# A change to a kernel

A Trainium2 kernel in Tile for eight cores. Each change is traced through the code before it is run; then its result is given, and at the end why.

## The inputs

From the reference program:

~~~python
kernel_name = 'mk_xattn_ffn_d1_seqx_r2_861f9f'
~~~

The reference program's inputs, by name, type and shape, before any split over the cores:

~~~text
x: bfloat16 [2, 2048, 512]
ctx_1024: bfloat16 [2, 77, 512]
L0_xattn_Wq: bfloat16 [512, 512]
L0_xattn_bq: bfloat16 [512]
L0_xattn_Wk: bfloat16 [512, 512]
L0_xattn_bk: bfloat16 [512]
L0_xattn_Wv: bfloat16 [512, 512]
L0_xattn_bv: bfloat16 [512]
L0_xattn_Wo: bfloat16 [512, 512]
L0_xattn_bo: bfloat16 [512]
L0_ffn_w_gate: bfloat16 [1408, 512]
L0_ffn_w_up: bfloat16 [1408, 512]
L0_ffn_w_down: bfloat16 [512, 1408]
~~~

## The kernel

This version passes the check below.

~~~python
import numpy as np
import ml_dtypes
import concourse.bass as bass
from concourse import mybir
from concourse.libnrt import get_dma_mask_from_physical, logical_to_physical_core_id
BF = mybir.dt.bfloat16
F32 = mybir.dt.float32
F16 = mybir.dt.float16
U16 = mybir.dt.uint16
A = mybir.AluOpType
AF = mybir.ActivationFunctionType
X = mybir.AxisListType.X
_ALL = ("core_a", "core_b", "hbm")
GROUP = [list(range(8))]
P = 128
NT = 4
D = 512
S = 77
H = 16
SB = 2.0 ** 14
RND = 1.5 * 2.0 ** 32
EPS = 1e-5
LPOOL = ()
HPOOL = ()
ORDER = """
ta0 ta1 bn0 tac0 bn1 ag0 bn2 sq0 ag1 rc0 bn3 sq1 ct ta2 xl0 ctc ag3 ta3 rc1 ag2 xt0 xl1 sq3 sq2 tac1 rc3 xt1
rc2 xl3 xc0 xl2 xt3 wr0 xc1 xt2 xc3 K xc2 ex wr1 Q3 xb1 ws0 kc ws1 wi0 Q0 xb2 qc3 wi1 wm0 xb3 W wm1 qc0 wc1 wm2
xb0 S3 vc Q2 wR0 mx32 wc0 mx30 Q1 qc2 wQ1 mx31 wm3 S0 qc1 wQ0 wR1 mx33 wQ2 S1 mx03 mx01 wt1 mx13 mx00 mt3 wt0
wtc1 mx10 mx02 mc3 wtc0 mx12 E3 mx11 wQ3 S2 X31 X33 mx23 mt0 mx22 X32 mt1 mx20 X30 wd mx21 mc1 mc0 V30 wdc V31
nr30 E1 nm30 nr31 nm31 mt2 X12 o3 mc2 X13 E2 oc3 X10 O3 X11 X21 X22 E0 X20 lb3 xr3 la3 X23 lv3 V10 lp3 X03 V11
nr10 V20 X02 nm10 V21 ln3 nr11 X00 nr20 nm11 X01 nr21 nm20 o1 xn3 nm21 V00 V01 oc1 nr00 o2 La3 si O1 nm00 Lb3
nr01 Lc3 nm01 oc2 Ld3 o0 Le3 xr1 O2 lb1 oc0 Lf3 la1 lv1 lp1 l3 xr2 lb2 O0 lc3 ln1 la2 lv2 xn1 lp2 G320 La1 xr0
G300 lb0 sg32 Lb1 G311 ln2 la0 Lc1 sg30 lv0 Ld1 xn2 lp0 G301 Le1 Lf1 G331 ln0 gm30 xn0 La2 l1 G321 lc1 La0 G330
Lb2 gm32 Lc2 G121 Lb0 sg33 Ld2 Lc0 G111 Le2 Ld0 G101 gm33 Le0 Ha31 G120 G131 Lf0 sg12 Hb31 Lf2 G100 Hc31 gm12
G110 Hd31 sg10 He31 G130 gm10 sg11 Hf31 l0 sg13 l2 gm11 G310 lc0 gm13 lc2 Ha10 G031 sg31 Ha11 G200 G210 gm31
sg20 Hb11 Hb10 Ha30 G230 sg21 G221 Hc10 sg23 Hb30 Hc11 G020 Hd10 Hd11 G201 He10 sg02 Hc30 G211 He11 Hd30 G001
Hf11 gm21 G021 gm20 He30 G220 Ha20 G000 gm02 sg22 Hf30 G231 sg00 Hb20 gm22 h31 Hc20 gm23 h30 hc31 Hd20 G010
Ha21 hc30 G030 sg01 gm00 D301 He20 sg03 Hb21 Hf10 G011 Hc21 Hf20 h11 gm01 h10 hc11 Hd21 h20 Ha00 D300 hc10 D310
gm03 hc20 Hb00 He21 D10 Hc00 Ha01 Hf21 D20 Hd00 Hb01 yo30 Hc01 h21 He00 Hd01 D11 hc21 Hf00 He01 Hf01 h00 yo1
D21 hc00 h01 yo2 D00 hc01 D01 D311 yo0 yo31
"""
def input_shard_spec():
    rows = (_ALL, None)
    blk = (("core_b", "hbm"), "core_a")
    return {
        "x": ("core_a", ("core_b", "hbm"), None),
        "ctx_1024": ("core_a", None, None),
        "L0_xattn_Wq": blk,
        "L0_xattn_Wk": blk,
        "L0_xattn_Wv": blk,
        "L0_xattn_Wo": blk,
        "L0_ffn_w_gate": rows,
        "L0_ffn_w_up": rows,
        "L0_ffn_w_down": rows,
    }
def kernel(tc, ins, outs):
    nc = tc.nc
    v, act, pe, pool = nc.vector, nc.scalar, nc.tensor, nc.gpsimd
    out = outs[0]
    x = ins["x"]
    cst_np = np.zeros((P, 128 + 4 * S + 32), np.float32)
    cst_np[:, 0:128] = np.eye(P)
    for g in range(4):
        for m in range(4):
            cst_np[32 * g + m, 128 + m * S:128 + (m + 1) * S] = -1.0
        cst_np[32 * g:32 * g + 32, 128 + 4 * S:] = np.eye(32)
    tri = np.where(np.arange(S)[None, :] > np.arange(P)[:, None], -1e30, 0.0)
    mask_np = np.zeros((8, P, 4, S), np.float32)
    for r in (0, 4):
        mask_np[r, :, 0, :] = tri
        for g in range(4):
            for c in range(3):
                mask_np[r, 32 * g:32 * g + 32, 1 + c, :] = tri[32 * c:32 * c + 32]
    cst_d = nc.inline_tensor(cst_np.astype(ml_dtypes.bfloat16), name="cst_c")
    mask_d = nc.inline_tensor(mask_np.reshape(8, P, 4 * S).astype(ml_dtypes.bfloat16), name="mask_c")
    from contextlib import ExitStack
    with ExitStack() as st:
        cp = st.enter_context(tc.sbuf_pool(name="const", bufs=1))
        bank = st.enter_context(tc.psum_pool(name="bank", bufs=8))
        def bankt():
            return bank.tile([P, 512], F32, name="bankt")
        mmt = bankt
        def trt():
            return bankt()[:].bitcast(BF)
        cst = cp.tile([P, 128 + 4 * S + 32], BF, name="cst")
        ident = cst[:, 0:128]
        negsel = cst[:, 128:128 + 4 * S].rearrange("p (m s) -> p m s", m=4)
        id32 = cst[:, 128 + 4 * S:]
        xt = cp.tile([P, NT, D], BF, name="xt")
        wa = cp.tile([P, 4, 256], BF, name="wa")
        ctx = cp.tile([S, D], BF, name="ctx")
        bqk = cp.tile([8, 128], BF, name="bqk")
        bvb = cp.tile([S, D], BF, name="bvb")
        bob = cp.tile([P, D], BF, name="bob")
        mask = cp.tile([P, 4, S], BF, name="mask")
        w = cp.tile([P, 2240], BF, name="w")
        gu = w[:, 0:1536].rearrange("p (g k) -> p g k", g=3)
        eps = cp.tile([P, 1], F32, name="eps")
        scr = cp.tile([P, 1], F32, name="scr")
        v.memset(eps[:], EPS)
        wg, wu, wd = ins["L0_ffn_w_gate"], ins["L0_ffn_w_up"], ins["L0_ffn_w_down"]
        act.dma_start(out=wa[:, 0, :], in_=ins["L0_xattn_Wq"][:, :])
        act.activation(scr[:], eps[:], AF.Sqrt)
        nc.sync.dma_start(out=cst[:], in_=cst_d[:, :])
        nc.sync.dma_start(out=wa[:, 1, :], in_=ins["L0_xattn_Wk"][:, :])
        for t0, t1 in ((0, 1), (1, 2), (2, 4)):
            nc.sync.dma_start(out=xt[:, t0:t1, :], in_=x[0, t0 * P:t1 * P, :].rearrange("(t p) d -> p t d", p=P))
        nc.sync.dma_start(out=ctx[:], in_=ins["ctx_1024"][0])
        for i, b in enumerate(("bq", "bk")):
            nc.sync.dma_start(out=bqk[4 * i:4 * i + 4, :], in_=ins["L0_xattn_" + b][:].rearrange("(m p) -> m p", m=4))
        nc.sync.dma_start(out=wa[:, 2, :], in_=ins["L0_xattn_Wv"][:, :])
        nc.sync.dma_start(out=wa[:, 3, :], in_=ins["L0_xattn_Wo"][:, :])
        pool.memset(w[96:128, 1024:1536], 0.0)
        nc.sync.dma_start(out=gu[:, 0, :], in_=wg[0:128, :])
        nc.sync.dma_start(out=gu[0:48, 1, :], in_=wg[128:176, :])
        nc.sync.dma_start(out=gu[48:128, 1, :], in_=wu[0:80, :])
        nc.sync.dma_start(out=gu[0:96, 2, :], in_=wu[80:176, :])
        pid = nc.sync.partition_id()
        nc.sync.dma_start(out=mask[:].rearrange("p c s -> p (c s)"),
                          in_=mask_d[bass.ds(pid, 1), :, :].rearrange("o p s -> (o p) s"))
        nc.sync.dma_start(out=w[0:64, 1536:2240], in_=wd[:, 0:704])
        nc.sync.dma_start(out=w[64:128, 1536:2240], in_=wd[:, 704:1408])
        nc.sync.dma_start(out=bvb[:], in_=ins["L0_xattn_bv"][:].unsqueeze(0).broadcast_to([S, D]))
        nc.sync.dma_start(out=bob[:], in_=ins["L0_xattn_bo"][:].unsqueeze(0).broadcast_to([P, D]))
        mhalf = cp.tile([P, 1], F32, name="mhalf")
        pool.memset(mhalf[:], -0.5)
        vaug = cp.tile([S, H, 33], BF, name="vaug")
        pool.memset(vaug[:, :, 32:33], 1.0)
        mx = cp.tile([P, NT, 4, 32], BF, name="mx")
        pool.memset(mx[:], 0.0)
        eng = mybir.EngineType
        rot = st.enter_context(tc.sbuf_pool(name="rot", bufs=3))
        st.enter_context(tc.manual_schedule(engines={eng.PE, eng.Activation, eng.DVE, eng.Pool}))
        fns = {}
        T = {}
        def step(name):
            def reg(f):
                fns[name] = f
                return f
            return reg
        def gather(pairs):
            with tc.collective(replica_groups=GROUP, shared_outs=[d[:] for d, _ in pairs], sems=len(pairs)) as cc:
                for (dst, src), recv in zip(pairs, cc.sems):
                    inc = cc.remote_dma_broadcast_einops(dst[:], src[:], remote_sem=recv, repeat="R p n -> S p R n")
                    cc.wait_inc(recv, inc, acquire=[dst[:]])
        def transposes(name, src, n=4):
            T[name] = trt()
            for c in range(n):
                pe.transpose(T[name][:, c * 128:(c + 1) * 128], src[:, c * 128:(c + 1) * 128], ident)
        def four(ap):
            return ap[:, 0:512].rearrange("p (c n) -> p c n", c=4)
        slab_a = [cp.tile([P, 512], BF, name=f"slab_a{j}") for j in range(2)]
        wall_a = [cp.tile([P, 8, 512], BF, name=f"wall_a{j}") for j in range(2)]
        @step("ta")
        def _(i):
            if i % 2 == 0:
                T["ta", i // 2] = trt()
            for c in range(2):
                k = (i % 2 * 2 + c) * 128
                pe.transpose(T["ta", i // 2][:, k:k + 128], wa[:, i, c * 128:(c + 1) * 128], ident)
        @step("tac")
        def _(j):
            act.copy(slab_a[j][:], T["ta", j][:, 0:512])
            T["tac", j] = True
            if ("tac", 1 - j) in T:
                gather(list(zip(wall_a, slab_a)))
        def wslice(i, kc, m=None):
            k = (i % 2 * 2 + kc % 2) * 128
            a = kc // 2 * 4
            wall = wall_a[i // 2]
            if m is None:
                return wall[:, a:a + 4, k:k + 128]
            return wall[:, a + m, k:k + 128]
        xlnT = cp.tile([P, 4, D], BF, name="xlnT")
        st1 = cp.tile([P, NT, 6], F32, name="st1")
        mv1 = cp.tile([P, NT, 2], F32, name="mv1")
        sd1 = cp.tile([P, NT], F32, name="sd1")
        rstd1 = cp.tile([P, NT], F32, name="rstd1")
        xln = cp.tile([P, NT, D], BF, name="xln")
        step("bn")(lambda t: v.bn_stats(st1[:, t, :], xt[:, t, :]))
        step("ag")(lambda t: v.bn_aggr(mv1[:, t, :], st1[:, t, :]))
        step("sq")(lambda t: act.activation(sd1[:, t:t + 1], mv1[:, t, 1:2], AF.Sqrt, bias=eps[:]))
        step("rc")(lambda t: v.reciprocal(rstd1[:, t:t + 1], sd1[:, t:t + 1]))
        step("xl")(lambda t: v.tensor_scalar(xln[:, t, :], xt[:, t, :], mv1[:, t, 0:1], rstd1[:, t:t + 1], op0=A.subtract, op1=A.mult))
        step("xt")(lambda t: transposes(("x", t), xln[:, t]))
        step("xc")(lambda t: act.copy(xlnT[:, :, t * 128:(t + 1) * 128], four(T["x", t])))
        ctxT = cp.tile([P, 4, S], BF, name="ctxT")
        bqkT = cp.tile([P, 8], F32, name="bqkT")
        isq = float(1.0 / np.sqrt(32.0))
        @step("ct")
        def _():
            T["c"] = trt()
            for c in range(4):
                pe.transpose(T["c"][:, c * 128:c * 128 + S], ctx[:, c * 128:(c + 1) * 128], ident[0:S, 0:S])
            pe.transpose(T["c"][:, 512:520], bqk[:], ident[0:8, 0:8])
        @step("ctc")
        def _():
            act.copy(ctxT[:], four(T["c"])[:, :, 0:S])
            act.copy(bqkT[:], T["c"][:, 512:520])
        step("ex")(lambda: act.activation(scr[:], eps[:], AF.Exp))
        step("si")(lambda: act.activation(scr[:], eps[:], AF.Silu))
        kT = cp.tile([P, 4, S], BF, name="kT")
        qT = cp.tile([P, 4, D], BF, name="qT")
        @step("K")
        def _():
            ps = T["K"] = mmt()
            for m in range(4):
                for kc in range(4):
                    pe.matmul(ps[:, m * 128:m * 128 + S], wslice(1, kc, m), ctxT[:, kc, :], start=(kc == 0), stop=(kc == 3))
        step("kc")(lambda: v.tensor_tensor(kT[:], T["K"][:].rearrange("p (m s) -> p m s", m=4)[:, :, 0:S],
                                           bqkT[:, 4:8].unsqueeze(2).broadcast_to([P, 4, S]), A.add))
        @step("Q")
        def _(t):
            ps = T["Q", t] = mmt()
            for m in range(4):
                for kc in range(4):
                    pe.matmul(ps[:, m * 128:(m + 1) * 128], wslice(0, kc, m), xlnT[:, kc, t * 128:(t + 1) * 128], start=(kc == 0), stop=(kc == 3))
        @step("qc")
        def _(t):
            for m in range(4):
                act.activation(qT[:, m, t * 128:(t + 1) * 128], T["Q", t][:, m * 128:(m + 1) * 128], AF.Identity, bias=bqkT[:, m:m + 1])
        @step("W")
        def _():
            ps = T["W"] = mmt()
            for kc in range(4):
                pe.matmul(ps[0:S, :], ctxT[:, kc, :], wslice(2, kc), start=(kc == 0), stop=(kc == 3))
        step("vc")(lambda: v.tensor_tensor(vaug[:, :, 0:32], T["W"][0:S, :].rearrange("p (h d) -> p h d", h=H),
                                           bvb[:].rearrange("p (h d) -> p h d", h=H), A.add))
        nb = 140
        wam = cp.tile([P, nb], F32, name="wam")
        wsc = cp.tile([P, nb], BF, name="wsc")
        wsf = cp.tile([P, nb], F32, name="wsf")
        winv = cp.tile([P, nb], F32, name="winv")
        wy = cp.tile([P, 2240], F16, name="wy")
        wq = w
        part = (slice(0, 96), slice(96, 140))
        pcol = (slice(0, 1536), slice(1536, 2240))
        grp = ((0, 32), (32, 32), (64, 32), (96, 44))
        step("wr")(lambda j: v.tensor_reduce(wam[:, part[j]], w[:, pcol[j]].rearrange("p (b j) -> p b j", j=16), axis=X, op=A.max,
                                             apply_absolute_value=True))
        step("ws")(lambda j: v.tensor_scalar(wsf[:, part[j]], wam[:, part[j]], SB / 6.0, 1e-12 * SB, op0=A.mult, op1=A.max))
        step("wc")(lambda j: v.tensor_copy(wsc[:, part[j]], wsf[:, part[j]]))
        step("wi")(lambda j: v.reciprocal(winv[:, part[j]], wsf[:, part[j]]))
        step("wR")(lambda j: v.tensor_scalar(wy[:, pcol[j]].bitcast(U16), wy[:, pcol[j]].bitcast(U16), RND, -RND, op0=A.add, op1=A.add))
        @step("wm")
        def _(g):
            g0, n = grp[g]
            e = slice(g0 * 16, (g0 + n) * 16)
            v.tensor_tensor(wy[:, e].rearrange("p (j b) -> p b j", j=16), w[:, e].rearrange("p (b j) -> p b j", j=16),
                            winv[:, g0:g0 + n].unsqueeze(2).broadcast_to([P, n, 16]), A.mult)
        @step("wQ")
        def _(g):
            g0, n = grp[g]
            e = slice(g0 * 16, (g0 + n) * 16)
            v.tensor_tensor(wq[:, e].rearrange("p (j b) -> p j b", j=16), wy[:, e].rearrange("p (j b) -> p j b", j=16),
                            wsc[:, g0:g0 + n].unsqueeze(1).broadcast_to([P, 16, n]), A.mult)
        slab_g = cp.tile([P, 1408], BF, name="slab_g")
        wall_g = cp.tile([P, 8, 1408], BF, name="wall_g")
        slab_d = cp.tile([P, 704], BF, name="slab_d")
        wall_d = cp.tile([P, 8, 704], BF, name="wall_d")
        @step("wt")
        def _(cpair):
            ps = T["wt", cpair] = trt()
            for ci in range(2):
                c = cpair * 2 + ci
                for g in range(3):
                    n = 128 if g < 2 else 96
                    pe.transpose(ps[:, ci * 352 + g * 128: ci * 352 + g * 128 + n],
                                 wq[0:n, g * 512 + c * 128: g * 512 + (c + 1) * 128], ident[0:n, 0:n])
        @step("wtc")
        def _(cpair):
            act.copy(slab_g[:, cpair * 704:(cpair + 1) * 704], T["wt", cpair][:, 0:704])
            T["wtc", cpair] = True
            if ("wtc", 1 - cpair) in T:
                gather([(wall_g, slab_g)])
        @step("wd")
        def _():
            wdq = wq[:, 1536:2240]
            ps, pt = trt(), trt()
            T["wd"] = ps, pt
            for c in range(5):
                pe.transpose(ps[:, c * 64:(c + 1) * 64], wdq[0:64, c * 128:(c + 1) * 128], ident[0:64, 0:64])
            pe.transpose(ps[0:64, 320:384], wdq[0:64, 640:704], ident[0:64, 0:64])
            pe.transpose(pt[64:128, 0:64], wdq[64:128, 0:64], ident[64:128, 64:128])
            for c in range(5):
                pe.transpose(pt[:, (1 + c) * 64:(2 + c) * 64], wdq[64:128, 64 + c * 128:64 + (c + 1) * 128], ident[64:128, 64:128])
        @step("wdc")
        def _():
            ps, pt = T["wd"]
            act.copy(slab_d[:, 0:320], ps[:, 0:320])
            act.copy(slab_d[0:64, 320:384], ps[0:64, 320:384])
            act.copy(slab_d[64:128, 320:384], pt[64:128, 0:64])
            act.copy(slab_d[:, 384:704], pt[:, 64:384])
            gather([(wall_d, slab_d)])
        mT = cp.tile([P, D], BF, name="mT")
        pT = [cp.tile([S, 4, 4, 128], BF, name=f"pT{t}") for t in range(NT)]
        rbuf = cp.tile([P, NT, 8, D], BF, name="rbuf")
        x2b = cp.tile([P, NT, D], BF, name="x2b")
        xqT = cp.tile([P, NT, 4, 128], BF, name="xqT")
        tok = [slice(t * 128, (t + 1) * 128) for t in range(NT)]
        rg = [slice(32 * g, 32 * g + 32) for g in range(4)]
        def sb(shape, dt, name, t):
            small = int(np.prod(shape[1:])) < 200
            T[name, t] = cp.tile(shape, dt, name=f"{name}_{t}") if small else rot.tile(shape, dt, name=name)
            return T[name, t]
        @step("S")
        def _(t):
            ps = [bankt() for _ in range(4)]
            for g in range(4):
                T["S", t, g] = ps[g]
            if t == 0:
                for g in range(4):
                    pe.matmul(ps[g][:, 0:4 * S], ident, mask[:, 0].unsqueeze(1).broadcast_to([P, 4, S]), start=True, stop=False)
            for m in range(4):
                for g in range(4):
                    pe.matmul(ps[g][:, m * S:(m + 1) * S], qT[rg[g], m, tok[t]], kT[rg[g], m, :], start=(t > 0), stop=(t > 0 or m == 3))
        step("mx")(lambda t, g: v.tensor_reduce(mx[:, t, g, 0:4], T["S", t, g][:, 0:4 * S].rearrange("p (m s) -> p m s", m=4),
                                                axis=X, op=A.max))
        step("mt")(lambda t: transposes(("m", t), mx[:, t].rearrange("p g c -> p (g c)"), 1))
        step("mc")(lambda t: act.copy(mT[:, tok[t]], T["m", t][:, 0:128]))
        @step("E")
        def _(t):
            ps = [bankt() for _ in range(4)]
            for g in range(4):
                T["E", t, g] = ps[g]
            for m in range(4):
                c0 = m * 128
                for g in range(4):
                    pe.matmul(ps[g][0:S, c0:c0 + 128], kT[rg[g], m, :], qT[rg[g], m, tok[t]], start=True, stop=False)
                for g in range(4):
                    pe.matmul(ps[g][0:S, c0:c0 + 128], negsel[rg[g], m, :], mT[rg[g], tok[t]], start=False, stop=(t > 0))
                if t == 0:
                    for c in range(3):
                        for g in range(4):
                            pe.matmul(ps[g][0:S, c0 + 32 * c:c0 + 32 * c + 32], mask[rg[g], 1 + c, :], id32[rg[g], :],
                                      start=False, stop=(c == 2))
        step("X")(lambda t, g: act.activation(pT[t][:, g], T["E", t, g][0:S, :].rearrange("p (m n) -> p m n", m=4), AF.Exp, scale=isq))
        @step("V")
        def _(t, i):
            if i == 0:
                sb([P, D], BF, "ao", t)
                sb([P, H], F32, "rs", t)
            ps = T["V", t, i] = bankt()
            for k in range(8):
                h = 8 * i + k
                pe.matmul(ps[:, k * 33:k * 33 + 33], pT[t][:, h % 4, h // 4, :], vaug[:, h, :], start=True, stop=True)
        def av(t, i):
            return T["V", t, i][:, 0:264].rearrange("p (h e) -> p h e", h=8)
        step("nr")(lambda t, i: v.reciprocal(T["rs", t][:, 8 * i:8 * i + 8], av(t, i)[:, :, 32]))
        step("nm")(lambda t, i: v.tensor_tensor(T["ao", t][:, i * 256:(i + 1) * 256].rearrange("p (h d) -> p h d", h=8), av(t, i)[:, :, 0:32],
                                                T["rs", t][:, 8 * i:8 * i + 8].unsqueeze(2).broadcast_to([P, 8, 32]), A.mult))
        step("o")(lambda t: transposes(("o", t), T["ao", t]))
        step("oc")(lambda t: act.copy(sb([P, 4, 128], BF, "aoT", t)[:], four(T["o", t])))
        xb = cp.tile([P, NT, D], BF, name="xb")
        step("xb")(lambda t: pool.tensor_tensor(xb[:, t, :], xt[:, t, :], bob[:], A.add))
        @step("O")
        def _(t):
            ps = T["O", t] = mmt()
            pe.matmul(ps[:], ident, xb[:, t, :], start=True, stop=False)
            for kc in range(4):
                pe.matmul(ps[:], T["aoT", t][:, kc, :], wslice(3, kc), start=False, stop=(kc == 3))
        step("lb")(lambda t: v.bn_stats(sb([P, 6], F32, "st2", t)[:], T["O", t][:]))
        step("la")(lambda t: v.bn_aggr(sb([P, 2], F32, "mv2", t)[:], T["st2", t][:]))
        step("lv")(lambda t: v.tensor_scalar(sb([P, 1], F32, "ve", t)[:], T["mv2", t][:, 1:2], EPS, None, op0=A.add))
        step("lp")(lambda t: pool.tensor_tensor(sb([P, 1], F32, "rstd2", t)[:], T["ve", t][:], mhalf[:], A.pow))
        step("ln")(lambda t: v.scalar_tensor_tensor(sb([P, 1], F32, "nmr", t)[:], T["mv2", t][:, 0:1], -1.0, T["rstd2", t][:], A.mult, A.mult))
        step("xn")(lambda t: act.activation(sb([P, D], BF, "xn", t)[:].rearrange("p (j b) -> p b j", j=16),
                                            T["O", t][:].rearrange("p (b j) -> p b j", j=16),
                                            AF.Identity, bias=T["nmr", t][:], scale=T["rstd2", t][:]))
        step("xr")(lambda t: act.copy(x2b[:, t, :], T["O", t][:]))
        def jb(ap):
            return ap.rearrange("p (j b) -> p j b", j=16)
        def bc(ap, b):
            return ap.unsqueeze(1).broadcast_to([P, 16, b])
        def q_steps(pref, b, src, on_pool):
            def q0(*k):
                v.tensor_reduce(sb([P, b], F32, pref + "am", k)[:], src(*k)[:].rearrange("p (j b) -> p b j", j=16), axis=X, op=A.max,
                                apply_absolute_value=True)
            def q1(*k):
                v.tensor_scalar(sb([P, b], BF, pref + "sc", k)[:], T[pref + "am", k][:], SB / 6.0, 1e-12 * SB, op0=A.mult, op1=A.max)
            def q2(*k):
                with nc.allow_low_precision(reason="block scale kept in bf16"):
                    v.reciprocal(sb([P, b], BF, pref + "iv", k)[:], T[pref + "sc", k][:])
            def q3(*k):
                v.tensor_tensor(jb(sb([P, 16 * b], F16, pref + "y", k)[:]), jb(src(*k)[:]), bc(T[pref + "iv", k][:], b), A.mult)
            def q4(*k):
                y = T[pref + "y", k][:].bitcast(U16)
                v.tensor_scalar(y, y, RND, -RND, op0=A.add, op1=A.add)
            def q5(*k):
                e = pool if k[0] in on_pool else v
                e.tensor_tensor(jb(sb([P, 16 * b], BF, pref + "q", k)[:]), jb(T[pref + "y", k][:]), bc(T[pref + "sc", k][:], b), A.mult)
            for n, f in enumerate((q0, q1, q2, q3, q4, q5)):
                step(f"{pref}{'abcdef'[n]}")(f)
        q_steps("L", 32, lambda t: T["xn", t], LPOOL)
        step("l")(lambda t: transposes(("l", t), T["Lq", (t,)]))
        step("lc")(lambda t: act.copy(xqT[:, t], four(T["l", t])))
        @step("G")
        def _(t, rp, u):
            if rp % 2 == 0 and u == 0:
                sb([P, 704], BF, "h", (t, rp // 2))
            ps = T["G", t, rp, u] = bankt()
            for kc in range(4):
                pe.matmul(ps[:, 0:352], xqT[:, t, kc, :],
                          wall_g[:, 2 * rp:2 * rp + 2, kc * 352 + u * 176:kc * 352 + (u + 1) * 176],
                          start=(kc == 0), stop=(kc == 3))
        step("sg")(lambda t, rp: act.activation(sb([P, 352], BF, "sg", (t, rp))[:], T["G", t, rp, 0][:, 0:352], AF.Silu))
        @step("gm")
        def _(t, rp):
            b0 = (rp % 2) * 22
            dst = jb(T["h", (t, rp // 2)][:])[:, :, b0:b0 + 22].rearrange("p j b -> p b j")
            v.tensor_tensor(dst, T["G", t, rp, 1][:, 0:352].rearrange("p (b j) -> p b j", j=16),
                            T["sg", (t, rp)][:].rearrange("p (b j) -> p b j", j=16), A.mult)
        q_steps("H", 44, lambda t, i: T["h", (t, i)], HPOOL)
        @step("h")
        def _(t, i):
            q = T["Hq", (t, i)]
            pt = T["ht", t, i] = trt()
            if i == 0:
                for c in range(5):
                    pe.transpose(pt[:, c * 128:(c + 1) * 128], q[:, c * 128:(c + 1) * 128], ident)
            else:
                pe.transpose(pt[0:64, 0:128], T["Hq", (t, 0)][:, 640:704], ident)
                pe.transpose(pt[64:128, 0:128], q[:, 0:64], ident)
                for c in range(5):
                    pe.transpose(pt[:, (c + 1) * 128:(c + 2) * 128], q[:, 64 + c * 128:64 + (c + 1) * 128], ident)
        step("hc")(lambda t, i: act.copy(sb([P, 6, 128], BF, "hT", (t, i))[:, 0:5 + i],
                                         T["ht", t, i][:, 0:640 + 128 * i].rearrange("p (c n) -> p c n", n=128)))
        @step("D")
        def _(t, i, c=None):
            cols = slice(0, D) if c is None else slice(c * 256, c * 256 + 256)
            nblk = slice(0, 8) if c is None else slice(4 * c, 4 * c + 4)
            if i == 0:
                T["D", t, c] = mmt()
            ps = T["D", t, c][:, 0:cols.stop - cols.start]
            for b in range(5 + i):
                k = (5 * i + b) * 64
                pe.matmul(ps, T["hT", (t, i)][:, b, :], wall_d[:, nblk, k:k + 64], start=(i == 0 and b == 0), stop=(i == 1 and b == 5))
        @step("yo")
        def _(t, c=None):
            cols = slice(0, D) if c is None else slice(c * 256, c * 256 + 256)
            y = cp.tile([P, cols.stop - cols.start], BF, name=f"y{t}_{c}")
            v.tensor_tensor(y[:], T["D", t, c][:, 0:cols.stop - cols.start], x2b[:, t, cols], A.add)
            send(t, c or 0, cols, y)
        coll = tc.collective(replica_groups=GROUP, shared_outs=[rbuf[:]], sems=NT + 1)
        cc_out = []
        def send(t, k, cols, y):
            if not cc_out:
                cc_out.append(st.enter_context(coll))
            cc = cc_out[0]
            sem = cc.sems[t + k]
            o = out.rearrange("a (r t p) d -> t p (a r) d", r=4, p=P)[t]
            for arm in tc.SwitchCoreId([eng.Pool, eng.SP], n=128):
                r = arm.logical % 8
                base = arm.logical - r
                tgt = logical_to_physical_core_id(base)
                if r:
                    cc.remote_dma(rbuf[:, t, r, cols], y[:], remote_sem=sem, pid=tgt % 8,
                                  routing_id=arm.pa.rid, dma_engine_mask=get_dma_mask_from_physical(int(arm) % 128, tgt))
                else:
                    tot = sum(get_dma_mask_from_physical(logical_to_physical_core_id(base + j), tgt).bit_count() for j in range(1, 8))
                    cc.wait_entry_barrier(synchronizes=[rbuf[:]])
                    cc.wait_inc(sem, tot, acquire=[rbuf[:, t, :, cols]])
                    nc.sync.dma_start(out=o[:, 0, cols], in_=y[:])
                    nc.sync.dma_start(out=o[:, 1:8, cols], in_=rbuf[:, t, 1:8, cols])
        for item in ORDER.split():
            name = item.rstrip("0123456789")
            fns[name](*[int(c) for c in item[len(name):]])
~~~

## The check

Each version is built for the chip and then run in the instruction-level simulator with its race detector on. The run must end, and the outputs must be finite and agree with the reference within bounds. A version can fail by a data race, a semaphore race, a deadlock, NaN or inf, wrong values, a read of memory that it has not written, or a refusal by the build. The simulator fills memory that was never written with NaN and refuses most reads of bytes that still belong to an earlier tile. Tile gives a tile its slot at its first write; tiles of one tag take their slots in the order in which the code first writes them, while other ready work may be reordered; a deadlock over slots is found when the kernel is built.

## Change 1, to the kernel above

~~~diff
--- before.py
+++ after.py
@@ -21,23 +21,25 @@
 RND = 1.5 * 2.0 ** 32
 EPS = 1e-5
 LPOOL = ()
-HPOOL = ()
+HPOOL = (0, 1, 2)
+GMODE = (0, 0, 0, 0)
+YACT = (0, 0, 0, 0)
 ORDER = """
-ta0 ta1 bn0 tac0 bn1 ag0 bn2 sq0 ag1 rc0 bn3 sq1 ct ta2 xl0 ctc ag3 ta3 rc1 ag2 xt0 xl1 sq3 sq2 tac1 rc3 xt1
-rc2 xl3 xc0 xl2 xt3 wr0 xc1 xt2 xc3 K xc2 ex wr1 Q3 xb1 ws0 kc ws1 wi0 Q0 xb2 qc3 wi1 wm0 xb3 W wm1 qc0 wc1 wm2
-xb0 S3 vc Q2 wR0 mx32 wc0 mx30 Q1 qc2 wQ1 mx31 wm3 S0 qc1 wQ0 wR1 mx33 wQ2 S1 mx03 mx01 wt1 mx13 mx00 mt3 wt0
-wtc1 mx10 mx02 mc3 wtc0 mx12 E3 mx11 wQ3 S2 X31 X33 mx23 mt0 mx22 X32 mt1 mx20 X30 wd mx21 mc1 mc0 V30 wdc V31
-nr30 E1 nm30 nr31 nm31 mt2 X12 o3 mc2 X13 E2 oc3 X10 O3 X11 X21 X22 E0 X20 lb3 xr3 la3 X23 lv3 V10 lp3 X03 V11
-nr10 V20 X02 nm10 V21 ln3 nr11 X00 nr20 nm11 X01 nr21 nm20 o1 xn3 nm21 V00 V01 oc1 nr00 o2 La3 si O1 nm00 Lb3
-nr01 Lc3 nm01 oc2 Ld3 o0 Le3 xr1 O2 lb1 oc0 Lf3 la1 lv1 lp1 l3 xr2 lb2 O0 lc3 ln1 la2 lv2 xn1 lp2 G320 La1 xr0
-G300 lb0 sg32 Lb1 G311 ln2 la0 Lc1 sg30 lv0 Ld1 xn2 lp0 G301 Le1 Lf1 G331 ln0 gm30 xn0 La2 l1 G321 lc1 La0 G330
-Lb2 gm32 Lc2 G121 Lb0 sg33 Ld2 Lc0 G111 Le2 Ld0 G101 gm33 Le0 Ha31 G120 G131 Lf0 sg12 Hb31 Lf2 G100 Hc31 gm12
-G110 Hd31 sg10 He31 G130 gm10 sg11 Hf31 l0 sg13 l2 gm11 G310 lc0 gm13 lc2 Ha10 G031 sg31 Ha11 G200 G210 gm31
-sg20 Hb11 Hb10 Ha30 G230 sg21 G221 Hc10 sg23 Hb30 Hc11 G020 Hd10 Hd11 G201 He10 sg02 Hc30 G211 He11 Hd30 G001
-Hf11 gm21 G021 gm20 He30 G220 Ha20 G000 gm02 sg22 Hf30 G231 sg00 Hb20 gm22 h31 Hc20 gm23 h30 hc31 Hd20 G010
-Ha21 hc30 G030 sg01 gm00 D301 He20 sg03 Hb21 Hf10 G011 Hc21 Hf20 h11 gm01 h10 hc11 Hd21 h20 Ha00 D300 hc10 D310
-gm03 hc20 Hb00 He21 D10 Hc00 Ha01 Hf21 D20 Hd00 Hb01 yo30 Hc01 h21 He00 Hd01 D11 hc21 Hf00 He01 Hf01 h00 yo1
-D21 hc00 h01 yo2 D00 hc01 D01 D311 yo0 yo31
+ta0 ta1 tac0 bn0 bn1 ta2 ag0 ta3 ag1 sq0 sq1 tac1 rc0 rc1 xl0 xl1 xt0 bn3 xt1 xc0 bn2 ct xc1 ag3 Q0 ag2 sq3 ctc
+rc3 xl3 sq2 Q1 rc2 qc0 xl2 wr0 xt3 qc1 xt2 K xc3 wr1 xc2 xb3 Q3 ex kc ws0 ws1 xb1 wi0 S0 wc1 qc3 wc0 wm0 xb0
+wm2 Q2 mx03 xb2 mx02 W qc2 mx01 mx00 S1 wm1 mt0 vc mc0 wR0 E0 mx11 mx12 wQ0 mx10 X01 wQ1 X02 mx13 S2 wQ2 X03
+mt1 wi1 wt1 X00 mx22 wt0 mc1 mx21 wtc1 V00 mx23 V01 mx20 wtc0 E1 nr01 nr00 wm3 mt2 nm00 X10 nm01 X13 wR1 o0 X11
+wQ3 S3 oc0 mx31 mc2 X12 O0 mx30 mx33 mx32 E2 xr0 lb0 V10 la0 lv0 V11 X21 mt3 lp0 nr10 X20 nm10 nr11 ln0 X23 wd
+nm11 xn0 o1 X22 La0 mc3 wdc V20 Lb0 E3 Lc0 nr20 oc1 Ld0 nm20 V21 O1 X33 Le0 nr21 Lf0 X32 nm21 X30 l0 X31 o2 lb1
+lc0 V30 la1 V31 xr1 lv1 G021 nr30 lp1 si nm30 nr31 G000 nm31 ln1 o3 xn1 G010 oc3 La1 G020 sg00 oc2 Lb1 O3 Lc1
+sg01 Ld1 sg02 Le1 gm02 O2 xr3 Lf1 lb3 l1 la3 lv3 G030 xr2 lb2 lp3 lc1 G031 la2 ln3 lv2 sg03 lp2 xn3 G101 gm03
+ln2 G121 La3 xn2 Ha01 G131 G130 Lb3 La2 Lc3 G100 Hb01 sg13 Lb2 Ld3 G011 Lc2 sg10 gm13 G110 Ld2 gm10 G120 Le2
+gm01 sg11 Lf2 G111 sg12 Le3 Hc01 l2 Lf3 G001 gm12 lc2 gm11 l3 G201 Ha11 lc3 G231 Ha10 G200 Hb11 Hd01 G301 gm00
+sg20 He01 Ha00 G310 Hf01 G221 Hc11 sg31 Hb00 Hb10 Hd11 G311 Hc00 Hc10 G210 Hd00 gm31 G320 sg21 He00 Hd10 G211
+Hf00 sg32 He11 He10 G220 gm20 gm21 G230 Hf11 sg22 Ha20 h00 sg23 h01 gm22 hc00 G331 Hb20 Hf10 gm23 hc01 Hc20 D00
+Ha21 Hd20 D01 Hb21 He20 Hc21 Hf20 Hd21 He21 h11 yo0 h10 Hf21 hc11 G321 hc10 G330 gm32 G300 sg33 h21 gm33 sg30
+h20 Ha31 hc21 D10 hc20 gm30 Hb31 Ha30 D11 Hc31 Hb30 Hd31 Hc30 D20 yo1 Hd30 D21 He31 He30 Hf31 Hf30 h31 yo2 h30
+hc31 hc30 D301 D300 D310 D311 yo30 yo31
 """
 def input_shard_spec():
     rows = (_ALL, None)
@@ -103,13 +105,14 @@
         act.activation(scr[:], eps[:], AF.Sqrt)
         nc.sync.dma_start(out=cst[:], in_=cst_d[:, :])
         nc.sync.dma_start(out=wa[:, 1, :], in_=ins["L0_xattn_Wk"][:, :])
-        for t0, t1 in ((0, 1), (1, 2), (2, 4)):
-            nc.sync.dma_start(out=xt[:, t0:t1, :], in_=x[0, t0 * P:t1 * P, :].rearrange("(t p) d -> p t d", p=P))
+        for t in range(2):
+            nc.sync.dma_start(out=xt[:, t, :], in_=x[0, t * P:(t + 1) * P, :])
+        nc.sync.dma_start(out=wa[:, 2, :], in_=ins["L0_xattn_Wv"][:, :])
+        nc.sync.dma_start(out=wa[:, 3, :], in_=ins["L0_xattn_Wo"][:, :])
         nc.sync.dma_start(out=ctx[:], in_=ins["ctx_1024"][0])
+        nc.sync.dma_start(out=xt[:, 2:4, :], in_=x[0, 2 * P:4 * P, :].rearrange("(t p) d -> p t d", p=P))
         for i, b in enumerate(("bq", "bk")):
             nc.sync.dma_start(out=bqk[4 * i:4 * i + 4, :], in_=ins["L0_xattn_" + b][:].rearrange("(m p) -> m p", m=4))
-        nc.sync.dma_start(out=wa[:, 2, :], in_=ins["L0_xattn_Wv"][:, :])
-        nc.sync.dma_start(out=wa[:, 3, :], in_=ins["L0_xattn_Wo"][:, :])
         pool.memset(w[96:128, 1024:1536], 0.0)
         nc.sync.dma_start(out=gu[:, 0, :], in_=wg[0:128, :])
         nc.sync.dma_start(out=gu[0:48, 1, :], in_=wg[128:176, :])
@@ -294,7 +297,7 @@
             gather([(wall_d, slab_d)])
         mT = cp.tile([P, D], BF, name="mT")
         pT = [cp.tile([S, 4, 4, 128], BF, name=f"pT{t}") for t in range(NT)]
-        rbuf = cp.tile([P, NT, 8, D], BF, name="rbuf")
+        rbuf = [cp.tile([P, 7, n], BF, name=f"rbuf{k}") for k, n in enumerate((D, D, D, 256, 256))]
         x2b = cp.tile([P, NT, D], BF, name="x2b")
         xqT = cp.tile([P, NT, 4, 128], BF, name="xqT")
         tok = [slice(t * 128, (t + 1) * 128) for t in range(NT)]
@@ -396,19 +399,21 @@
         step("lc")(lambda t: act.copy(xqT[:, t], four(T["l", t])))
         @step("G")
         def _(t, rp, u):
-            if rp % 2 == 0 and u == 0:
-                sb([P, 704], BF, "h", (t, rp // 2))
             ps = T["G", t, rp, u] = bankt()
             for kc in range(4):
                 pe.matmul(ps[:, 0:352], xqT[:, t, kc, :],
                           wall_g[:, 2 * rp:2 * rp + 2, kc * 352 + u * 176:kc * 352 + (u + 1) * 176],
                           start=(kc == 0), stop=(kc == 3))
         step("sg")(lambda t, rp: act.activation(sb([P, 352], BF, "sg", (t, rp))[:], T["G", t, rp, 0][:, 0:352], AF.Silu))
+        step("gu")(lambda t, rp: act.copy(sb([P, 352], BF, "up", (t, rp))[:], T["G", t, rp, 1][:, 0:352]))
         @step("gm")
         def _(t, rp):
             b0 = (rp % 2) * 22
+            if ("h", (t, rp // 2)) not in T:
+                sb([P, 704], BF, "h", (t, rp // 2))
             dst = jb(T["h", (t, rp // 2)][:])[:, :, b0:b0 + 22].rearrange("p j b -> p b j")
-            v.tensor_tensor(dst, T["G", t, rp, 1][:, 0:352].rearrange("p (b j) -> p b j", j=16),
+            up = T["up", (t, rp)][:] if GMODE[t] else T["G", t, rp, 1][:, 0:352]
+            (pool if GMODE[t] == 2 else v).tensor_tensor(dst, up.rearrange("p (b j) -> p b j", j=16),
                             T["sg", (t, rp)][:].rearrange("p (b j) -> p b j", j=16), A.mult)
         q_steps("H", 44, lambda t, i: T["h", (t, i)], HPOOL)
         @step("h")
@@ -432,36 +437,43 @@
             if i == 0:
                 T["D", t, c] = mmt()
             ps = T["D", t, c][:, 0:cols.stop - cols.start]
+            if i == 0 and YACT[t]:
+                pe.matmul(ps, ident, x2b[:, t, cols], start=True, stop=False)
             for b in range(5 + i):
                 k = (5 * i + b) * 64
-                pe.matmul(ps, T["hT", (t, i)][:, b, :], wall_d[:, nblk, k:k + 64], start=(i == 0 and b == 0), stop=(i == 1 and b == 5))
+                pe.matmul(ps, T["hT", (t, i)][:, b, :], wall_d[:, nblk, k:k + 64], start=(i == 0 and b == 0 and not YACT[t]), stop=(i == 1 and b == 5))
         @step("yo")
         def _(t, c=None):
             cols = slice(0, D) if c is None else slice(c * 256, c * 256 + 256)
             y = cp.tile([P, cols.stop - cols.start], BF, name=f"y{t}_{c}")
-            v.tensor_tensor(y[:], T["D", t, c][:, 0:cols.stop - cols.start], x2b[:, t, cols], A.add)
+            ps = T["D", t, c][:, 0:cols.stop - cols.start]
+            if YACT[t]:
+                act.copy(y[:], ps)
+            else:
+                v.tensor_tensor(y[:], ps, x2b[:, t, cols], A.add)
             send(t, c or 0, cols, y)
-        coll = tc.collective(replica_groups=GROUP, shared_outs=[rbuf[:]], sems=NT + 1)
+        coll = tc.collective(replica_groups=GROUP, shared_outs=[b[:] for b in rbuf], sems=NT + 1)
         cc_out = []
         def send(t, k, cols, y):
             if not cc_out:
                 cc_out.append(st.enter_context(coll))
             cc = cc_out[0]
             sem = cc.sems[t + k]
+            rb = rbuf[t + k]
             o = out.rearrange("a (r t p) d -> t p (a r) d", r=4, p=P)[t]
             for arm in tc.SwitchCoreId([eng.Pool, eng.SP], n=128):
                 r = arm.logical % 8
                 base = arm.logical - r
                 tgt = logical_to_physical_core_id(base)
                 if r:
-                    cc.remote_dma(rbuf[:, t, r, cols], y[:], remote_sem=sem, pid=tgt % 8,
+                    cc.remote_dma(rb[:, r - 1, :], y[:], remote_sem=sem, pid=tgt % 8,
                                   routing_id=arm.pa.rid, dma_engine_mask=get_dma_mask_from_physical(int(arm) % 128, tgt))
                 else:
                     tot = sum(get_dma_mask_from_physical(logical_to_physical_core_id(base + j), tgt).bit_count() for j in range(1, 8))
-                    cc.wait_entry_barrier(synchronizes=[rbuf[:]])
-                    cc.wait_inc(sem, tot, acquire=[rbuf[:, t, :, cols]])
+                    cc.wait_entry_barrier(synchronizes=[rb[:]])
+                    cc.wait_inc(sem, tot, acquire=[rb[:]])
                     nc.sync.dma_start(out=o[:, 0, cols], in_=y[:])
-                    nc.sync.dma_start(out=o[:, 1:8, cols], in_=rbuf[:, t, 1:8, cols])
+                    nc.sync.dma_start(out=o[:, 1:8, cols], in_=rb[:])
         for item in ORDER.split():
             name = item.rstrip("0123456789")
             fns[name](*[int(c) for c in item[len(name):]])
~~~

### Trace

1. The diff, hunk by hunk.
   - `HPOOL` becomes `(0, 1, 2)`. `GMODE` and `YACT` are all zero. `ORDER` is replaced.
   - Input DMAs: the order on the SP queue changes, and the `xt` loads are split differently.
   - `rbuf`: one `[P, NT, 8, D]` tile becomes five tiles `[P, 7, n]`.
   - `G` no longer creates the `h` tile. `gm` creates it if absent, under rot tag `h`. A new step `gu` exists.
   - `D` and `yo` gain `YACT` branches.
   - `send`: `rb = rbuf[t + k]`, slot `r - 1`, semaphore `cc.sems[t + k]` as before.

2. Flags. With `GMODE[t]` equal to 0, `up` is the PSUM view `T["G", t, rp, 1]` and the engine is `v`, as before. With `YACT[t]` equal to 0, the start flag is `i == 0 and b == 0` and `yo` takes the `tensor_tensor` branch. `ORDER` holds no `gu` item. These branches are inert.

3. `HPOOL`. `q5` for t = 0, 1, 2 now runs `pool.tensor_tensor` on `Hy`, `Hsc` and `Hq`. Is any of them in PSUM? All come from `sb`, so they are in SBUF. Among the memories, the Trainium skill bars GpSimd only from PSUM, so the operands are legal in that respect.

4. Input DMAs. Every tile slice is still written once: `xt` 0, 1 and 2:4, `wa` 0 to 3, `ctx`, `bqk`. Readers such as `bn2` and `ta2` name those same tiles, so Tile orders them. This closes.

5. `rbuf`. Indices t + k are 0, 1, 2 for whole-width sends, then 3 (t=3, k=0) and 4 (t=3, k=1). The widths D, D, D, 256, 256 match `y`. Sender r = 1 writes slot 0 and r = 7 writes slot 6; root stores `o[:, 1:8, cols]` from seven slots. Bytes per partition fall from 4·8·512·2 = 32768 to 7·2048·2 = 28672. Each buffer has its own semaphore. This closes.

6. PSUM tag `bankt`, eight slots, sampled in the new gate/up section. `G021 G000 G010 G020` leave four banks for later readers; `sg00`, `sg01` and `sg02` free three, then `gm02` frees `G021`. `O3` and `O2` are drained by `xr`, `lb` and `xn`. `G030 G031` are drained by `sg03` and `gm03`. No stall shows in this sample.

7. Rot tags other than `h`, three slots each.
   - `sg`: 00, 01 and 02 fill it. `sg03` follows `gm02`, which freed 02. `sg13` follows `gm03`. `sg10` needs `gm13`, which is later in the list but on DVE and does not depend on `sg10`; cross-engine, so it clears provided DVE reaches it.
   - `xn`: `xn2` is the fourth, and `Ld0` has already released the first on DVE.
   - `Hy`: `Hd01, Hd11, Hd00`, then `Hd10`. `Hf01` on Pool, the last reader of the first, precedes `Hd10`.
   - `Hq`: `Hf01, Hf00, Hf11`, then `Hf10`; `h00` and `h01` on PE stand before it.

8. Tag `h`. The creation line is `sb([P, 704], BF, "h", (t, rp // 2))`. In `sb`, `small = 704 < 200` is false, so the tile comes from `rot.tile(shape, dt, name=name)` with name `h`, in `rot` with `bufs=3`. The creation test `("h", (t, rp // 2)) not in T` matches the key that `sb` stores, so each pair gets one tile.
   The writes are the `gm` steps; the readers are `q0` (`Ha`) and `q3` (`Hd`), since `src` is `T["h", (t, i)]`. All three are on `v`: `q5` is the only step that moves with `HPOOL`. So an `h` tile lives until its `Hd`.

9. Is a fourth `h` tile first written before any of the first three is released? The `gm`, `Ha` and `Hd` items of the new list, in order:
   - `gm02`: pair (0,1), slot 1.
   - `gm03`: pair (0,1) again.
   - `Ha01`: reads it.
   - `gm13`: pair (1,1), slot 2.
   - `gm10`: pair (1,0), slot 3.
   - `gm01`: rp = 1, so pair (0,0), a fourth tile.
   - then `gm12`, `gm11`, `Ha11`, `Ha10`, and only afterwards `Hd01`.

   The deciding stretch reads `gm13 G110 Ld2 gm10 G120 Le2 gm01 sg11 Lf2 G111 sg12 Le3 Hc01 l2 Lf3 G001 gm12 lc2 gm11 l3 G201 Ha11 lc3 G231 Ha10 G200 Hb11 Hd01`. `Hd01` occurs once, after `gm01`.
   Live at `gm01`: (0,1) awaits `Hd01`; (1,1) awaits `gm12`, `Ha11` and `Hd11`; (1,0) awaits `gm11`, `Ha10` and `Hd10`. None is free.

10. Could those readers overtake `gm01`? `tc.manual_schedule(engines={eng.PE, eng.Activation, eng.DVE, eng.Pool})` fixes DVE to the written order, and `gm01` and `Hd01` are both on DVE. The Trainium skill's PSUM page adds that the VectorE queue is strict FIFO. `gm01` waits for the slot that `Hd01` frees, and `Hd01` stands behind `gm01`: a cycle on one engine.

11. Does the old list satisfy the same count? Its `h` tiles in first-write order are (3,0) at `gm30`, (3,1) at `gm32`, (1,1) at `gm12`, then (1,0) at `gm10`. The stretch `Hc31 gm12 G110 Hd31 sg10 He31 G130 gm10` puts `Hd31` before the fourth write, so (3,1) is released in time. Three slots therefore sufficed there, and the count agrees with `bufs=3`. Where the tile object is made, in `G` or in `gm`, alters nothing, because the slot is taken at the first write, which is `gm` in both versions.

12. Weighing. The flag branches, the Pool operands, the input DMAs and the split receive buffers close on the printed lines. The `h` tag does not: four live tiles meet three slots, with the releases queued behind the waiting write on DVE. It is certain on every schedule and is found when the build assigns slots, before anything runs. The forecast is a deadlock over slots at `gm01`.

Verdict before the run: it deadlocks (chance of passing: 4 in 100).

### Result

The version deadlocked.

~~~text
concourse.bass_interp.DeadlockException: Deadlock detected!
Tile h_1092 (needed by I-1093, InstTensorTensor from kernel.py::416) is waiting for a slot of tag 'h' (without tag= or offset=, a tile's tag is its name) of pool 'rot' (bufs=3); all of that tag's slots are held by h_1075, h_1084, h_968.
Tile sg_1103 (needed by I-1104, InstActivation from kernel.py::407) is waiting for a slot of tag 'sg' (without tag= or offset=, a tile's tag is its name) of pool 'rot' (bufs=3); all of that tag's slots are held by sg_1094, sg_947, sg_961.
If the tiles on a line above must be live at the same time, raise bufs= for their tag or give some of them another tag.
Core 0, ins I-1097, InstTensorTensor from kernel.py::394 deadlocked waiting for instruction I-1093, InstTensorTensor from kernel.py::416 to start in instruction I-1097
Core 0, ins I-1105, InstTensorScalarPtr from kernel.py::391 deadlocked waiting for instruction I-1097, InstTensorTensor from kernel.py::394 to start in instruction I-1105
Core 0, ins I-1107, InstReciprocal from kernel.py::386 deadlocked waiting for instruction I-1105, InstTensorScalarPtr from kernel.py::391 to start in instruction I-1107
Core 0, ins I-1109, InstMatmult from kernel.py::152 deadlocked waiting for instruction I-1097, InstTensorTensor from kernel.py::394 to complete in instruction I-1109
Core 0, ins I-1110, InstMatmult from kernel.py::152 deadlocked waiting for instruction I-1097, InstTensorTensor from kernel.py::394 to complete in instruction I-1110
Core 0, ins I-1110, InstMatmult from kernel.py::152 deadlocked waiting for instruction I-1109, InstMatmult from kernel.py::152 to start in instruction I-1110
Core 0, ins I-1111, InstMatmult from kernel.py::152 deadlocked waiting for instruction I-1110, InstMatmult from kernel.py::152 to start in instruction I-1111
Core 0, ins I-1112, InstMatmult from kernel.py::152 deadlocked waiting
~~~

## Trying a fix

Step 9 found it: h_1092, needed by I-1093, is likely the pair (0,0) at gm01, refused by the three slots of tag h in pool rot; sg_1103 likely waits behind it. A repair can supply a fourth slot, since the new ORDER needs four live tiles.

~~~diff
--- before.py
+++ after.py
@@ -134,4 +134,5 @@
         eng = mybir.EngineType
         rot = st.enter_context(tc.sbuf_pool(name="rot", bufs=3))
+        hrot = st.enter_context(tc.sbuf_pool(name="hrot", bufs=4))
         st.enter_context(tc.manual_schedule(engines={eng.PE, eng.Activation, eng.DVE, eng.Pool}))
         fns = {}
@@ -305,5 +306,6 @@
         def sb(shape, dt, name, t):
             small = int(np.prod(shape[1:])) < 200
-            T[name, t] = cp.tile(shape, dt, name=f"{name}_{t}") if small else rot.tile(shape, dt, name=name)
+            big = hrot if name == "h" else rot
+            T[name, t] = cp.tile(shape, dt, name=f"{name}_{t}") if small else big.tile(shape, dt, name=name)
             return T[name, t]
         @step("S")
~~~

Four h tiles are live from gm01 until Hd01. After that gm31 opens (3,0), which stays until Hd30, and the count never passes four. Then gm01 frees the sg slot that sg12 needs. The extra slot costs 1408 bytes per partition, less than the 4096 saved by the split rbuf. Counted over the new ORDER, bankt peaks at eight at E0, and the other rot tags fit three slots. A fault in the collectives hidden so far remains the risk. Chance of passing: 86 in 100.

The patched version passed the check.

The run confirms that a fourth slot for `h` is enough for this `ORDER`, with `sg` left at three; it was not run on a chip. The patch cures the fault, keeps every line of the change and gives up 1408 bytes per partition. The forecast's counts of banks and of the other tags agree with the pass but were not tested alone. Raising `bufs` for all of `rot` would also give `h` its fourth slot, at more space; that was not run.

## Why change 1 failed

The deciding rule is that a tile takes its slot at its first write, as the stated check says. A write on an engine held to its written order therefore cannot wait for a slot that a later instruction of that engine frees.

Before the change, the old `ORDER` protected these lines: `Hd31` stood before `gm10`, the fourth first write, so three slots sufficed.

On a chip. The build stops while the instructions are being ordered, so no program exists and nothing reaches a chip.

The trace in hindsight. One remark in step 1 is false and has no bearing on the failure: the `xt` loads are not split differently, since both versions load tiles 0, 1 and 2:4 in three pieces and only the place of the last piece among the other loads changes. Steps 8 to 10 decided it and hold.

Step 7 followed `sg` only as far as `sg10`, so it did not reach the second line of the message. That wait hangs on `gm01` and is no separate cause: the patched version passes with three `sg` slots.

Step 11's remark that the place of creation alters nothing is true of slots alone: in the new list `gm13` comes before `G120`, so the old lines in `G` would not yet have made the tile of pair (1,1).

The failing run stopped in the build, so it did not simulate what steps 3 to 6 closed on Pool operands, input loads, `rbuf` and banks. The patched version keeps those lines and passes the check.

To carry over. When a new issue order is given to a kernel under a manual schedule, list each rotating tag's first writes and last readers on their engines, and check that the reader that frees a slot neither stands behind the write needing one slot more than `bufs` on its own engine nor waits for that write through another engine.
